# A change to a kernel

A Trainium2 kernel in raw Bass. Each change is traced through the code before it is run; then its result is given, and at the end why.

## The inputs

From the reference program:

~~~python
kernel_name = 'mk_seq_postln_d1_jaxref_r4_d14bf5'
~~~

The reference program's inputs, by name, type and shape:

~~~text
L0_attn_x: float32 [2, 4096, 256]
L0_attn_Wq: float32 [256, 256]
L0_attn_bq: float32 [256]
L0_attn_Wk: float32 [256, 256]
L0_attn_bk: float32 [256]
L0_attn_Wv: float32 [256, 256]
L0_attn_bv: float32 [256]
L0_attn_Wo: float32 [256, 256]
L0_attn_bo: float32 [256]
L0_ffn_W_r: float32 [256, 256]
L0_ffn_W_k: float32 [256, 256]
L0_ffn_W_v: float32 [256, 256]
L0_ffn_mu_r: float32 [256]
L0_ffn_mu_k: float32 [256]
~~~

## The kernel

This version passes the check below. Parts that the changes do not touch are left out, as marked.

~~~python
from contextlib import ExitStack
import concourse.bass as bass
from concourse import mybir
F32 = mybir.dt.float32
BF16 = mybir.dt.bfloat16
F16 = mybir.dt.float16
I32 = mybir.dt.int32
ALU = mybir.AluOpType
ACT = mybir.ActivationFunctionType
NB, L, D, H, DH = 2, 4096, 256, 16, 16
NT = L // 128
U = max(1, min(512, int(0.6 * 512)))
SCALE = 0.25
EPS = 1e-5
A_COLS = (U + 15) // 16
# ... lines 16 to 22 stand in the diff
NE = 10
PVLAG = 6
HEAD0 = [sum(n for _, _, n in GROUPS[:g]) for g in range(len(GROUPS) + 1)]
SEL0 = [21 * g + HEAD0[g] for g in range(len(GROUPS))]
DIGITS = [(30, 1)] + [(s, 3) for s in range(28, -1, -2)]
NP = 2 * NT
XW = 4 * 128 + 16
ONE_BANK = ("flip", "cnt", "cut", "need", "rank1", "rank2", "idx")
def after(engine, semaphore, value):
    if value > 0:
        engine.wait_ge(semaphore, value)
class Seq:
    def __init__(self, semaphore):
        self.semaphore, self.n = semaphore, 0
    def mark(self, instruction):
        instruction.then_inc(self.semaphore, 1)
        self.n += 1
        return self.n
# ... lines 41 to 49 stand in the diff
            b = spare[state["turn"] % len(spare)]
            if b != state["open"]:
                return b
    def tokens(b, fast):
        yield [("xload", b, c) for c in range(4)] + ([("qzero",)] if b == 0 else [])
        if not fast:
            for _ in range(12):
                yield None
        for c in range(8):
            for k in range(2):
                yield [("xt", b, c, k, "C%d" % k if fast else bank())] + ([("xload", b, c + 4)] if k and c < 4 else [])
        yield [("kbar", b, bank())]
    def keys(b, half, fast):
        for c in range(4):
            k = (2 * b + half) * 12 + 2 * c
            for hi in (1, 0):
                bk = state["open"] = bank()
                for part in range(3):
                    yield [("kmm", b, half, c, hi, part, bk)]
                state["open"] = None
            for src in ("kt", "kn"):
                yield [("split", k + (src == "kn"), src, b, half, c, fast)]
                for _ in range(0 if fast else 2):
                    yield []
    def queries(b, half, cs, fast):
        for c in cs:
            k = (2 * b + half) * 12 + 8 + c
            for j in range(2):
                bk = state["open"] = bank()
                for part in range(3):
                    yield [("qmm", b, half, c, j, part, bk)]
                state["open"] = None
# ... lines 82 to 89 left out
    def values(b):
        for t in range(NT):
            for part in range(3):
                if part == 0:
                    bk = state["open"] = bank()
                yield [("val", b, t, part, bk)]
            state["open"] = None
    def select(g):
        n = GROUPS[g][2]
        gaps = 0 if tail[0] else 1
        yield [("sel", g)]
        for _ in range(3 * gaps):
            yield []
        yield [("flip", g, bank())]
        for _ in range(gaps):
            yield []
        for i, (_, w) in enumerate(DIGITS):
            if gaps:
                for j in range(w):
                    yield [("cmp", g, i, j)]
                yield []
            else:
                yield [("cmp", g, i, j) for j in range(w)]
            bk = bank()
            yield [("cnt", g, i, bk), ("digit", g, i, bk)]
        for _ in range(3 * gaps):
            yield []
        yield [("cut", g, bank())]
        for _ in range(3 * gaps):
# ... lines 119 to 121 left out
        for _ in range(4 * gaps):
            yield []
        yield [("rank2", g, bank())]
        yield [("slots", g)]
        for _ in range(3 * gaps):
            yield []
        m = 2 if gaps else 4
        for j in range(0, 16, m):
            yield [("ob", g, j, m)]
        for j in range(0, A_COLS, m):
            yield [("oa", g, j, m)]
        for _ in range(4 * gaps):
            yield []
# ... lines 135 to 155 stand in the diff
            hl, kc = divmod(i, NT)
# ... lines 157 to 169 stand in the diff
            yield step
            if j >= 0 and j % NT == NT - 1:
                yield [("fin", g, j // NT)]
                yield [("otr", g, j // NT, bank()), ("put", g, j // NT)]
                yield []
    def feed(b, late):
        for k in range(NT + 9):
            step = []
            for n in (9, 8, 7, 6, 5, 4, 1, 0, 3, 2):
                t = k - n
                if not 0 <= t < NT:
                    continue
                if n in (2, 6, 7):
                    for f in ("f6", "f6k") if n == 6 else ("f%d" % n,):
                        bk = state["open"] = bank()
                        for part in range(2):
                            yield step + [(f, b, t, part, bk, late)]
                            step = []
                        state["open"] = None
                elif n in (1, 4):
                    step.append(("f%d" % n, b, t, bank(), late))
                else:
                    step.append(("f%d" % n, b, t, late))
                if n == 0:
                    yield step
                    step = []
            if step:
                yield step
    def background():
        yield from queries(0, 0, (2, 3), False)
        yield [("qload", 0, 1)]
        yield from keys(0, 1, False)
        yield from queries(0, 1, range(4), False)
        done.add("p0")
        yield from values(0)
        yield from tokens(1, False)
        for half in range(2):
            yield from keys(1, half, False)
            yield from queries(1, half, range(4), False)
        done.add("p1")
        yield from values(1)
        yield [("vones",)]
        done.add("v1")
        while not set(range(G1)) <= done:
            yield None
# ... lines 215 to 231 stand in the diff
    back, att, sel = background(), attention(), selection()
    hold = 0
    plan += [("head", 0), ("qload", 0, 0), ("azero",)]
    for n in range(NB * H):
        while n == 7 and "p0" not in done or n >= 15 and "p1" not in done:
            plan.extend(next(back) or [])
        if n + 1 < NB * H:
            plan.append(("head", n + 1))
        for p in range(NP):
            plan.append(("main", n * NP + p))
            if n + 1 < NB * H and p == 35:
                plan.append(("qload", n + 1, 0))
            step = next(sel, None) or []
            plan.extend(step)
            if "P" not in spare and any(token[0] in ONE_BANK for token in step):
# ... lines 247 to 249 left out
                continue
            step = next(att, None)
            if step is None:
                step = next(back, None)
            plan.extend(step or [])
        if n + 1 < NB * H:
            plan.append(("qload", n + 1, 1))
        if n + 1 in HEAD0:
            g = HEAD0.index(n + 1) - 1
            plan.append(("cap", g))
# ... lines 260 to 275 stand in the diff
def attention_rwkv(nc, x, Wq, bq, Wk, bk, Wv, bv, Wo, bo, W_r, W_k, W_v, mu_r, mu_k, out):
    ctx = ExitStack()
    with ctx:
        def sb(name, shape, dt=F32):
            return ctx.enter_context(nc.sbuf_tensor(name, shape, dt))
        def sem(name):
            return ctx.enter_context(nc.semaphore(name))
        QSC = nc.dram_tensor("QSC", [NB, 2, D, L], F16, kind="Internal").ap()
        KTC = nc.dram_tensor("KTC", [NB, 2, D, 3 * L // 2], F16, kind="Internal").ap()
        QN, AO = ([nc.dram_tensor(f"{n}{b}", [L, w], F32, kind="Internal").ap() for b in range(NB)]
                  for n, w in (("QN", H * (DH + 1)), ("AO", D)))
        IDX = nc.dram_tensor("IDX", [len(GROUPS), 8, 384], I32, kind="Internal").ap()
        QNr, AOr = ([v.rearrange("n (h d) -> (n h) d", d=d) for v in vs] for vs, d in ((QN, DH + 1), (AO, DH)))
# ... lines 289 to 291 left out
        VF = sb("VF", [128, NT * H * VW + 96], F16)
        VS = VF[:, 0:NT * H * VW].rearrange("p (t h d) -> p t h d", t=NT, d=VW)
# ... lines 294 to 301 left out
        W2 = {n: sb("W_" + n, [128, 2, D]) for n in ("k", "o", "rT", "kT", "vT")}
        WH = {n: (sb(f"W{n}h", [128, 2, D], F16), sb(f"W{n}l", [128, 2, D], F16)) for n in ("k", "q", "v")}
        ident = sb("ident", [128, 128])
        identh = sb("identh", [128, 128], F16)
# ... lines 306 to 308 left out
        bvb = sb("bvb", [128, D])
        bob = sb("bob", [128, D])
        zero = E[0][:, 0:D]
# ... lines 312 to 315 left out
        SCR = sb("SCR", [128, 8768])
# ... lines 317 to 323 left out
        QG = SCR[:, 4608:5016].rearrange("p (k d) -> p k d", d=DH + 1)
        QST = SCR[:, 5400:6936].bitcast(F16).rearrange("p (k d) -> p k d", d=128)
# ... lines 326 to 329 left out
        SB = [sb(f"S{g}", [128, 2, n, 16]) for g, (_, _, n) in enumerate(GROUPS)]
# ... lines 331 to 347 left out
        idxs = [sb(f"idxs{i}", [128, 8, 3], I32) for i in range(len(GROUPS))]
# ... lines 349 to 354 left out
        FF = VF[:, 0:NT * H * VW].bitcast(F32)
        room = [0]
        def ff_tiles(count, w=D):
# ... lines 358 to 361 left out
        faT, fm0, fm1, fk, fk2 = ([c.rearrange("p (k n) -> p k n", k=2) for c in ff_tiles(2)] for _ in range(5))
        fmp = [c.rearrange("p (k n) -> p k n", k=2) for c in ff_tiles(2)]
        x1T = [c.rearrange("p (k n) -> p k n", k=2) for c in ff_tiles(3, 258)]
        fo = [*ff_tiles(2), W2["k"][:, 0, :], W2["k"][:, 1, :]]
        fst = sb("fst", [128, 2, 6])
        fmv = sb("fmv", [128, 4, 2])
        frs = sb("frs", [128, 4, 2])
        CP = ctx.enter_context(nc.psum_tensor("CP", [128, 2, 512], F32))
        BP = ctx.enter_context(nc.psum_tensor("BP", [128, 512], F32))
        PV = ctx.enter_context(nc.psum_tensor("PV", [128, 512], F32))
        DP = ctx.enter_context(nc.psum_tensor("DP", [128, 2, 1024], F32))
# ... lines 373 to 379 stand in the diff
        l_h = [sem(f"l_h{i}") for i in range(2)]
        l_out = [sem(f"l_out{i}") for i in range(4)]
        consts, wsplit, zeroed, ffw_pe, ffw_act = (sem(n) for n in ("consts", "wsplit", "zeroed", "ffw_pe", "ffw_act"))
        vones_pool = sem("vones_pool")
        q_act, q_dve, q_pool = sem("q_act"), sem("q_dve"), sem("q_pool")
        xt_pe, xt_act, xt_dve, kb_pe, kb_dve = (sem(n) for n in ("xt_pe", "xt_act", "xt_dve", "kb_pe", "kb_dve"))
        kp_pe, kp_act, kp_dve = (sem(n) for n in ("kp_pe", "kp_act", "kp_dve"))
        s_hi, s_lo = sem("s_hi"), sem("s_lo")
        qp_pe, qp_act, qt_pe, qt_act, qn_z = (sem(n) for n in ("qp_pe", "qp_act", "qt_pe", "qt_act", "qn_z"))
        val_pe, val_act, val_dve = (sem(n) for n in ("val_pe", "val_act", "val_dve"))
        sc_c, sc_d, ab_full, rowmax, cap = (sem(n) for n in ("sc_c", "sc_d", "ab_full", "rowmax", "cap"))
        sel_thr = sem("sel_thr")
        sel_st, sel_cmp, sel_pe, sel_cnt, sel_m = (sem(n) for n in ("sel_st", "sel_cmp", "sel_pe", "sel_cnt", "sel_m"))
        sel_sl, sel_f, sel_ob, sel_tk, sel_oa, sel_ix = (sem(n) for n in (
            "sel_sl", "sel_f", "sel_ob", "sel_tk", "sel_oa", "sel_ix"))
        arr, ah_pe, ah_act, s_pe, ex_act, el_g, el_d = (sem(n) for n in (
            "arr", "ah_pe", "ah_act", "s_pe", "ex_act", "el_g", "el_d"))
        pv_pe, ot_act, ot_pe, og_dve = (sem(n) for n in ("pv_pe", "ot_act", "ot_pe", "og_dve"))
        f_t0, f_at, f_xb, f_yp, f_y, f_s1, f_r1, f_x1 = (sem(n) for n in (
            "f_t0", "f_at", "f_xb", "f_yp", "f_y", "f_s1", "f_r1", "f_x1"))
        f_t1, f_x1T, f_fmp, f_mx, f_r, f_th, f_k, f_rl, f_sq = (sem(n) for n in (
            "f_t1", "f_x1T", "f_fmp", "f_mx", "f_r", "f_th", "f_k", "f_rl", "f_sq"))
        f_v, f_o1, f_o2, f_s2, f_r2, f_o3, f_z = (sem(n) for n in (
            "f_v", "f_o1", "f_o2", "f_s2", "f_r2", "f_o3", "f_z"))
        ctx.enter_context(nc.allow_non_contiguous_dma(reason="columns, indices and maxima are small"))
        plan = schedule()
        low = {}
        for token in plan:
            if token[0] == "st":
                a = (HEAD0[token[1]] + token[2]) * NT + token[3]
                low[a] = (token[5], 1 + sum(on == token[5] for on, _ in low.values()))
        el_of = {"G": el_g, "D": el_d}
        late_of = {k: i for i, k in enumerate(token[1:3] for token in plan if token[0] == "f4" and token[4])}
# ... lines 413 to 416 left out
        def group_of(n):
            return next(g for g in range(len(GROUPS)) if HEAD0[g] <= n < HEAD0[g + 1])
        block = ctx.enter_context(nc.Block())
        @block.tensor
        def _(pe):
            owed = {}
            def claim(bank):
                banks = {"D0": ("D0", "D00", "D01"), "D1": ("D1", "D10", "D11"), "D00": ("D00", "D0"), "D01": ("D01", "D0"),
                         "D10": ("D10", "D1"), "D11": ("D11", "D1")}.get(bank, (bank,))
# ... lines 426 to 433 left out
            def ffw():
                for i, n in enumerate(fraw):
                    src = fraw[n][0][:, 0:512].rearrange("p (k c) -> p k c", k=2)
                    o = claim("C%d" % (i % 2))
                    if i == 0:
                        pe.wait_ge(l_w, W_ALL)
# ... lines 440 to 467 left out
            def kmm(b, half, c, hi, part, bank):
# ... lines 469 to 473 left out
                r = products(o.rearrange("p (j n) -> p j n", j=4), "k", slice(4 * cc, 4 * cc + 4), slice(128 * half, 128 * half + 128), True, part)
# ... lines 475 to 477 left out
            def qmm(b, half, c, j, part, bank):
# ... lines 479 to 482 left out
                r = products(o.rearrange("p (j n) -> p j n", j=4), "q", slice(4 * cc, 4 * cc + 4), slice(128 * half, 128 * half + 128), True, part)
# ... lines 484 to 492 left out
            def val(b, t, part, bank):
# ... lines 494 to 497 left out
                r = products(o[:, 0:D], "v", t, slice(0, D), False, part)
# ... lines 499 to 501 left out
            def main(p):
# ... lines 503 to 514 left out
                o = claim("D%d" % u)
# ... lines 516 to 518 left out
                owed["D%d" % u] = ((rowmax, p + 1),)
            def flip(g, bank):
                rows = 16 * GROUPS[g][2]
# ... lines 522 to 528 left out
            def cnt(g, i, bank):
                rows, w = 16 * GROUPS[g][2], DIGITS[i][1]
# ... lines 531 to 535 left out
            def cut(g, bank):
                rows = 16 * GROUPS[g][2]
# ... lines 538 to 542 left out
            def masks(g):
                n = GROUPS[g][2]
                return [m[:].rearrange("p t h -> p (t h)")[:, 0:NT * n].rearrange("p (t h) -> p t h", h=n)
                        for m in (msk, msk2, msk3)]
            def need_(g, bank):
                n = GROUPS[g][2]
# ... lines 549 to 554 left out
            def prefix(g, o, m):
                n = GROUPS[g][2]
# ... lines 557 to 571 left out
            def idx(g, h, bank):
                n = GROUPS[g][2]
                o = claim(bank)
                if h == 0:
                    pe.wait_ge(sel_tk, 16 * (g + 1))
                    pe.wait_ge(sel_oa, A_COLS * (g + 1))
                for j in range(NT):
                    i = pe.matmul(o[0:A_COLS, 0:16], OA[:, :, n * j + h], OB[:, :, n * j + h], start=j == 0,
                                  stop=j == NT - 1)
                i.then_inc(sel_pe, 1)
                owed[bank] = ((sel_ix, HEAD0[g] + h + 1),)
            def qt(g, hl, bank):
                hx = HEAD0[g] + hl
# ... lines 585 to 592 stand in the diff
                o = claim(bank)
                if kc == 0:
                    pe.wait_ge(consts, 2)
                    pe.wait_ge(l_a[hx % 2], 64 * (hx // 2 + 1))
                    pe.wait_ge(ah_act, hx + 1)
                pe.matmul(o[:, 0:U], KA[hx % 2][:, 128 * kc:128 * kc + 128], QT[hx % 2][:, 0:U], start=True,
                          stop=True).then_inc(s_pe, 1)
                owed[bank] = ((ex_act, hx * NT + kc + 1),)
            def pv(g, hl, kc):
                hx = HEAD0[g] + hl
                a, h = hx * NT + kc, hx % H
                if kc == 0:
                    claim("P")
                    pe.wait_ge(val_dve, 32 * (hx // H + 1))
                    if hx // H:
# ... lines 608 to 610 left out
                v = V[hx // H][0][:, (kc * H + h) * VW:(kc * H + h) * VW + 128]
                pe.matmul(PV[:, 0:U], v, EH[a % NE], start=kc == 0, stop=False)
                pe.matmul(PV[:, 0:U], v, EL[a % NE], start=False,
                          stop=kc == NT - 1).then_inc(pv_pe, 1)
                owed["P"] = ((ot_act, hx + 1),)
            def otr(g, hl, bank):
                hx = HEAD0[g] + hl
                o = claim(bank)
                pe.wait_ge(ot_act, hx + 1)
                for c in range(3):
                    r = pe.transpose(o[:, 64 * c:64 * c + 2 * DH + 1], OT[hx % 2][:, 128 * c:128 * c + 128],
                                     ident[0:2 * DH + 1, 0:2 * DH + 1])
                r.then_inc(ot_pe, 1)
                owed[bank] = ((og_dve, hx + 1),)
# ... lines 625 to 630 left out
            def product(o, a, w, c):
                return pe.matmul(o[:, 0:D], a[:, c, :], w[:, c, :], start=c == 0, stop=c == 1)
# ... lines 633 to 676 left out
            stages = dict(xt=xt, kbar=kbar, ffw=ffw, kmm=kmm, qmm=qmm, qtr=qtr, val=val, main=main, flip=flip, cnt=cnt, cut=cut, need=need_, rank1=rank1,
                          rank2=rank2, idx=idx, qt=qt, st=st, pv=pv, otr=otr, f1=f1, f2=f2, f4=f4, f6=f6, f6k=f6k, f7=f7)
            for stage, *args in plan:
# ... lines 680 to 682 left out
        def _(act):
            seq = Seq(q_act)
# ... lines 685 to 729 left out
            def qtr(b, half, c, j, bank):
                qm = (2 * b + half) * 4 + c
                act.wait_ge(qn_z, 1)
                after(act, l_q, 16 * qm)
# ... lines 734 to 736 left out
            def val(b, t, part, bank):
# ... lines 738 to 742 left out
                act.mul(V[b][1][:, t, :, 0:DH], BANK[bank][:, 0:D].rearrange("p (h d) -> p h d", d=DH),
# ... lines 744 to 749 left out
            def flip(g, bank):
                rows = 16 * GROUPS[g][2]
# ... lines 752 to 755 left out
            def qt(g, hl, bank):
                hx = HEAD0[g] + hl
                after(act, s_pe, NT * (hx - 1))
                act.wait_ge(ah_pe, hx + 1)
                act.copy(QT[hx % 2][:, 0:U], BANK[bank].bitcast(F16)[:, 0:U]).then_inc(ah_act, 1)
            def st(g, hl, kc, bank, on):
                a = (HEAD0[g] + hl) * NT + kc
                if a == 0:
                    act.wait_ge(l_z, 32)
# ... lines 765 to 767 left out
            def fin(g, hl):
                hx = HEAD0[g] + hl
                after(act, ot_pe, hx - 1)
                act.wait_ge(consts, 2)
                act.wait_ge(pv_pe, NT * (hx + 1))
                act.copy(OT[hx % 2][:, 0:U], PV[0:2 * DH + 1, 0:U]).then_inc(ot_act, 1)
# ... lines 774 to 778 left out
            def f4(b, t, bank, late):
# ... lines 780 to 785 left out
                q = seq.mark(act.copy(x1T[k % 3][:, :, 1:129], sv))
# ... lines 787 to 794 left out
            def f6(b, t, part, bank, late):
# ... lines 796 to 800 left out
                act.activation(fr[k % 2], BANK[bank][:, 0:D], ACT.Tanh, scale=0.5).then_inc(f_th, 1)
# ... lines 802 to 812 left out
            stages = dict(xt=xt, ffw=ffw, kmm=kmm, split=split, qmm=qmm, qtr=qtr, val=val, main=main, flip=flip, qt=qt, st=st, fin=fin,
                          f1=f1, f4=f4, f6=f6, f6k=f6k)
            for stage, *args in plan:
# ... lines 816 to 818 left out
        def _(dve):
            seq = Seq(q_dve)
# ... lines 821 to 826 left out
            def kbar(b, bank):
                q = seq.mark(dve.reduce_sum(xbar[:], xpart[:], mybir.AxisListType.X))
                dve.wait_ge(q_dve, q)
                dve.tensor_scalar(xbar[:], xbar[:], 1.0 / L, None, ALU.mult).then_inc(kb_dve, 1)
# ... lines 831 to 833 left out
                q = seq.mark(dve.tensor_tensor(cols[:, KB], BANK[bank][:, 0:2], cols[:, BK], ALU.add))
                dve.wait_ge(q_dve, q)
                dve.tensor_tensor(cols[:, SH], cols[:, BK], cols[:, KB], ALU.subtract).then_inc(kb_dve, 1)
            def kmm(b, half, c, hi, part, bank):
                if part == 2 and not hi:
# ... lines 839 to 842 left out
                    dve.tensor_scalar(kt[:, 0:512], BANK[bank][:, 0:512], cols[:, SH.start + half:SH.start + half + 1], None,
                                      ALU.add).then_inc(kp_dve, 1)
            def split(k, src, b, half, c, fast):
                if not fast:
                    return
                if src == "kn":
                    after(dve, l_s[k % 2], 32 * (k // 2))
                    dve.wait_ge(s_lo, k)
                    dve.tensor_scalar(sp2[k % 2][1][:, 0:512], sp2[1 - k % 2][1][:, 512:1024], -1.0, None,
                                      ALU.mult).then_inc(s_lo, 1)
# ... lines 853 to 855 left out
            def val(b, t, part, bank):
# ... lines 857 to 860 left out
                dve.scalar_tensor_tensor(out=V[b][1][:, t, :, DH:2 * DH], in0=sv, scalar=1.0 / WS, in1=V[b][1][:, t, :, 0:DH],
                                         op0=ALU.mult, op1=ALU.subtract).then_inc(val_dve, 1)
            def main(p):
                n, t, u = p // NP, p // 2 % NT, p % 2
                g = group_of(n)
                hl = n - HEAD0[g]
# ... lines 867 to 871 left out
                dve.tensor_tensor_reduce(out=JK[p % 2][:], in0=BANK["D%d" % u], in1=AB[p % 3][:], scale=1.0,
                                         scalar=-3.0e38, op0=ALU.add, op1=ALU.max,
                                         accum_out=SPr[:, t, hl, u:u + 1]).then_inc(rowmax, 1)
            def capture(g):
                n = GROUPS[g][2]
                dve.wait_ge(rowmax, NP * HEAD0[g + 1])
# ... lines 878 to 888 left out
            def sel(g):
                after(dve, sel_pe, SEL0[g] - HEAD0[g] + HEAD0[g - 1] - 3 if g else 0)
                last[0] = seq.mark(dve.memset(best[:, 0, 0:1], 0.0))
            def cmp(g, i, j):
# ... lines 893 to 905 left out
            def digit(g, i, bank):
# ... lines 907 to 910 left out
                dve.scalar_tensor_tensor(out=old[:, 1:1 + w], in0=BANK[bank][0:rows, 0:w], scalar=float(U),
                                         in1=limits[0:rows, 0:w], op0=ALU.is_ge, op1=ALU.mult).then_inc(sel_cnt, 1)
# ... lines 913 to 917 left out
                dve.wait_ge(q_dve, seq.mark(r))
                last[0] = seq.mark(dve.tensor_tensor(test[0:rows, 0:3], new[:, 0:1].bitcast(I32).broadcast_to([rows, 3]),
                                                     steps[0:rows, i + 1, :], ALU.bitwise_or))
            def cut(g, bank):
                n, _, (m1, m2, *_) = views(g)
# ... lines 923 to 929 left out
            def need_(g, bank):
                n = GROUPS[g][2]
                dve.wait_ge(sel_pe, SEL0[g] + 19)
                dve.tensor_scalar(need[:, 0:n], BANK[bank][:, 0:n], -1.0, float(U), ALU.mult, ALU.add).then_inc(sel_m, 1)
            def rank1(g, bank):
                n, _, (m1, m2, m3, *_) = views(g)
                dve.wait_ge(sel_m, 5 * g + 3)
                dve.wait_ge(sel_pe, SEL0[g] + 20)
                q = seq.mark(dve.tensor_tensor(m3, BANK[bank][:, 0:NT * n].rearrange("p (t h) -> p t h", h=n),
                                               need[:, 0:n].unsqueeze(1).broadcast_to([128, NT, n]), ALU.is_le))
                dve.wait_ge(q_dve, q)
                q = seq.mark(dve.tensor_tensor(m3, m3, m2, ALU.mult))
                dve.wait_ge(q_dve, q)
                dve.tensor_tensor(m3, m3, m1, ALU.add).then_inc(sel_m, 1)
            def rank2(g, bank):
                n, (_, _, m3f, sf, *_), _ = views(g)
                dve.wait_ge(sel_pe, SEL0[g] + 21)
                dve.tensor_tensor(sf, BANK[bank][:, 0:NT * n], m3f, ALU.mult).then_inc(sel_m, 1)
            def slots(g):
                n, (_, _, _, sf, si, bi), _ = views(g)
                dve.wait_ge(sel_m, 5 * g + 5)
                after(dve, sel_f, g)
                q = seq.mark(dve.tensor_scalar(si, sf, -1.0, None, ALU.add))
                dve.wait_ge(q_dve, q)
                q = seq.mark(dve.tensor_scalar(bi, si, 15, None, ALU.bitwise_and))
                dve.wait_ge(q_dve, q)
                dve.tensor_scalar(si, si, 4, None, ALU.arith_shift_right).then_inc(sel_sl, 1)
            def ob(g, j0, m):
                n = GROUPS[g][2]
# ... lines 959 to 966 left out
            def oa(g, j0, m):
                n = GROUPS[g][2]
                for j in range(j0, j0 + m):
                    dve.tensor_scalar(OA[:, j, 0:NT * n], fa[:, 0:NT * n], float(j), None, ALU.is_equal).then_inc(sel_oa, 1)
            def idx(g, h, bank):
                after(dve, l_i, 64 * g)
                dve.wait_ge(sel_tk, 16 * (g + 1))
                dve.wait_ge(sel_pe, SEL0[g] + 22 + h)
                dve.scalar_tensor_tensor(out=idw[:, h, :], in0=BANK[bank][0:A_COLS, 0:16], scalar=16.0, in1=hoff[:, h, :],
                                         op0=ALU.mult, op1=ALU.add).then_inc(sel_ix, 1)
            def st(g, hl, kc, bank, on):
                if on == "D":
                    a = (HEAD0[g] + hl) * NT + kc
# ... lines 980 to 982 left out
            def otr(g, hl, bank):
                hx = HEAD0[g] + hl
                sv = BANK[bank][:, 0:192].rearrange("p (c d) -> p c d", c=3)
                dve.wait_ge(ot_pe, hx + 1)
                after(dve, og_dve, hx)
                dve.reciprocal(rec[:], sv[:, :, 2 * DH])
                q = seq.mark(dve.tensor_copy(osum[:], sv[:, :, 0:DH]))
                dve.wait_ge(q_dve, q)
                q = seq.mark(dve.tensor_tensor(osum[:], osum[:], sv[:, :, DH:2 * DH], ALU.add))
                dve.wait_ge(q_dve, q)
                after(dve, l_o[hx % 2], 48 * (hx // 2))
                dve.tensor_tensor(OG[hx % 2][:], osum[:], rec[:].unsqueeze(2).broadcast_to([128, 3, DH]),
                                  ALU.mult).then_inc(og_dve, 1)
            folded = {}
            def stats(src, i, q, done, count):
                if i in folded:
                    dve.wait_ge(*folded[i])
                n = seq.mark(dve.bn_stats(fst[:, i, :], src))
                dve.wait_ge(q_dve, n)
                dve.bn_aggr(fmv[:, q, :], fst[:, i, :]).then_inc(done, 1)
                folded[i] = (done, count)
            def f2(b, t, part, bank, late):
# ... lines 1005 to 1011 left out
                dve.tensor_tensor(fh[j], BANK[bank][:, 0:D], fx[k % 3], ALU.add).then_inc(f_y, 1)
                dve.wait_ge(f_y, k + 1)
                stats(fh[j], j, j, f_s1, k + 1)
            def f3(b, t, late):
                if late:
# ... lines 1017 to 1021 left out
                    dve.tensor_scalar(fx1[k % 4], fh[j], fmv[:, j, 0:1], frs[:, j, 0:1], ALU.subtract,
                                      ALU.mult).then_inc(f_x1, 1)
            def f5(b, t, late):
                if late:
# ... lines 1026 to 1031 left out
                    for m, ca in enumerate((MR, MK)):
                        fm = (fm0, fm1)[m][k % 2]
                        for c in range(2):
                            i = dve.scalar_tensor_tensor(out=fm[:, c, :], in0=cur[:, c, :],
                                                         scalar=cols[:, ca.start + c:ca.start + c + 1],
                                                         in1=fmp[m][:, c, :], op0=ALU.mult, op1=ALU.add)
                    i.then_inc(f_mx, 1)
            def f7(b, t, part, bank, late):
# ... lines 1040 to 1045 left out
                dve.scalar_tensor_tensor(out=fo[k % 4], in0=fr[k % 2], scalar=1.0, in1=BANK[bank][:, 0:D], op0=ALU.add,
                                         op1=ALU.mult).then_inc(f_o1, 1)
                if late:
                    dve.wait_ge(f_o1, k + 1)
                    dve.tensor_tensor(fo[k % 4], fo[k % 4], fx1[k % 4], ALU.add).then_inc(f_o2, 1)
# ... lines 1051 to 1055 left out
            def f9(b, t, late):
                if late:
# ... lines 1058 to 1060 left out
                    dve.tensor_scalar(fo[k % 4], fo[k % 4], fmv[:, q, 0:1], frs[:, q, 0:1], ALU.subtract,
                                      ALU.mult).then_inc(f_o3, 1)
            stages = dict(xt=xt, kbar=kbar, kmm=kmm, split=split, val=val, main=main, cap=capture, sel=sel, cmp=cmp,
                          digit=digit, cut=cut, need=need_, rank1=rank1, rank2=rank2, slots=slots, ob=ob, oa=oa, idx=idx,
                          st=st, otr=otr, f2=f2, f3=f3, f5=f5, f7=f7, f8=f8, f9=f9)
            for stage, *args in plan:
# ... lines 1067 to 1069 left out
        def _(pool):
            seq = Seq(q_pool)
            def dup(o, v):
                return pool.tensor_scalar(o, v, 1.0, 0.0, ALU.mult, ALU.add)
            def setup():
# ... lines 1075 to 1077 left out
                q = seq.mark(pool.memset(halfc[:], -0.5))
                pool.wait_ge(q_pool, q)
                pool.affine_select(out=ident[:], in_=ident[:], compare_op=ALU.not_equal, fill=1.0, base=0,
                                   pattern=[[-1, 128]], channel_multiplier=1)
                q = seq.mark(pool.affine_select(out=trib[:], in_=onesb[:], compare_op=ALU.is_ge, fill=0.0, base=0,
                                                pattern=[[1, 128]], channel_multiplier=-1))
                pool.wait_ge(q_pool, q)
                pool.tensor_copy(identh[:], ident[:]).then_inc(consts, 1)
                pool.iota(tokc[:], pattern=[[128, NT]], base=-L // 2, channel_multiplier=1,
                          allow_small_or_imprecise_dtypes=True)
                for i in range(2):
                    q = seq.mark(pool.memset(OT[i][:], 1.0))
                pool.wait_ge(q_pool, q)
                pool.memset(KA[0][64:128, :], MC)
                q = seq.mark(pool.memset(KA[1][64:128, :], MC))
                pool.wait_ge(q_pool, q)
                pool.memset(VF[:, NT * H * VW:], 0.0)
# ... lines 1095 to 1098 left out
                q = seq.mark(pool.affine_select(out=same[:], in_=onesb[:].rearrange("p (j q) -> p j q", q=16),
                                                compare_op=ALU.is_ge, fill=0.0, base=0, pattern=[[-16, 8], [0, 16]],
                                                channel_multiplier=1))
                pool.wait_ge(q_pool, q)
# ... lines 1103 to 1105 left out
                pool.wait_ge(l_w, W_ALL)
                for n, sc in (("k", WS / 2), ("q", WS), ("v", WS)):
                    w, (wh, wl) = wraw[n], WH[n]
                    pool.wait_ge(q_pool, seq.mark(pool.tensor_scalar(w, w, sc, 0.0, ALU.mult, ALU.add)))
                    pool.wait_ge(q_pool, seq.mark(pool.tensor_copy(wh[:], w)))
                    pool.tensor_tensor(wl[:], w, wh[:], ALU.subtract).then_inc(wsplit, 1)
                pool.tensor_scalar(cols[:, BK], cols[:, BK], WS / 2, None, ALU.mult)
                pool.tensor_scalar(cols[:, BQ], cols[:, BQ], WS, None, ALU.mult)
                pool.tensor_scalar(cols[:, MR1], cols[:, MR], -1.0, 1.0, ALU.mult, ALU.add)
                pool.tensor_scalar(cols[:, MK1], cols[:, MK], -1.0, 1.0, ALU.mult, ALU.add).then_inc(wsplit, 1)
            def vones():
                pool.wait_ge(val_pe, NT * NB)
# ... lines 1118 to 1120 left out
            def split(k, src, b, half, c, fast):
# ... lines 1122 to 1125 left out
                if src == "kn":
                    h2, l2 = sp2[1 - k % 2]
                    pool.wait_ge(s_lo, k)
                    pool.tensor_scalar(hi[:, 0:512], h2[:, 512:1024], -1.0, 0.0, ALU.mult, ALU.add).then_inc(s_hi, 1)
                    pool.tensor_scalar(lo[:, 0:512], l2[:, 512:1024], -1.0, 0.0, ALU.mult, ALU.add).then_inc(s_lo, 1)
# ... lines 1131 to 1140 left out
            def slots(g):
                n = GROUPS[g][2]
# ... lines 1143 to 1146 left out
                after(pool, sel_ix, HEAD0[g])
                pool.wait_ge(q_pool, seq.mark(pool.iota(hoff[:], pattern=[[1, 8], [0, 16]],
                                                        base=16 * (L // 2) + GROUPS[g][1], channel_multiplier=0)))
            def ob(g, j0, m):
                n = GROUPS[g][2]
                tk = tokc[:].unsqueeze(2).broadcast_to([128, NT, n])
                for j in range(j0, j0 + m):
                    v = OB[:, j, 0:NT * n].rearrange("p (t h) -> p t h", h=n)
                    pool.wait_ge(sel_ob, 16 * g + j + 1)
                    pool.tensor_tensor(v, v, tk, ALU.mult).then_inc(sel_tk, 1)
            def qgzero():
                pool.wait_ge(l_s[0], 32 * 24)
                pool.wait_ge(l_s[1], 32 * 24)
                pool.wait_ge(l_q, 16 * 16)
                pool.wait_ge(xt_pe, 32)
# ... lines 1162 to 1194 stand in the diff
                if on == "G":
                    a = (HEAD0[g] + hl) * NT + kc
                    after(pool, pv_pe, a - NE + 1)
                    pool.wait_ge(ex_act, a + 1)
                    pool.tensor_tensor(EL[a % NE], E[a % NE][:], EH[a % NE], ALU.subtract).then_inc(el_g, 1)
            def put(g, hl):
                hx = HEAD0[g] + hl
                b, h = divmod(hx, H)
                i = hx % 2
                ixf = idxs[g][:].rearrange("p h c -> p (h c)")
                bv3 = bvb[:, DH * h:DH * h + DH].unsqueeze(1).broadcast_to([128, 3, DH])
                pool.wait_ge(og_dve, hx + 1)
                pool.wait_ge(q_pool, seq.mark(pool.tensor_tensor(OG[i][:], OG[i][:], bv3, ALU.add)))
                pool.wait_ge(l_z, 32)
                for c, (_, w) in enumerate(CH):
                    k = 3 * hl + c
                    pool.indirect_dma_start(
                        out=AOr[b], out_offset=bass.IndirectOffsetOnAxis(ap=ixf[0:w, k:k + 1], axis=0),
                        in_=OG[i][0:w, c, :], in_offset=None).then_inc(l_o[i], 16)
            def rstd(q, late):
                v, r = fmv[:, q, :], frs[:, q, :]
                pool.wait_ge(q_pool, seq.mark(pool.tensor_scalar(r[:, 0:1], v[:, 1:2], EPS, None, ALU.add)))
                i = pool.tensor_tensor(r[:, 0:1], r[:, 0:1], halfc[:], ALU.pow)
                if not late:
                    pool.wait_ge(q_pool, seq.mark(i))
                    pool.wait_ge(q_pool, seq.mark(pool.tensor_tensor(r[:, 1:2], v[:, 0:1], r[:, 0:1], ALU.mult)))
                    i = pool.tensor_scalar(r[:, 1:2], r[:, 1:2], -1.0, 0.0, ALU.mult, ALU.add)
                return i
            def f1(b, t, bank, late):
                k = NT * b + t
                if t == 0:
                    after(pool, f_o3, NT * b)
                    pool.wait_ge(pv_pe, NT * H)
                    pool.memset(x1T[k % 3][:, :, 0:1], 0.0).then_inc(f_z, 1)
                pool.wait_ge(l_f[k % 3], 32 * (k // 3 + 1))
                pool.tensor_tensor(fx[k % 3], fx[k % 3], bob[:], ALU.add).then_inc(f_xb, 1)
# ... lines 1231 to 1237 left out
            def f3(b, t, late):
                if not late:
# ... lines 1240 to 1244 left out
                    pool.tensor_scalar(fx1[k % 4], fh[k % 2], r[:, 0:1], r[:, 1:2], ALU.mult, ALU.add).then_inc(f_x1, 1)
            def f5(b, t, late):
# ... lines 1247 to 1253 left out
                for m, (ca, cb) in enumerate(((MR, MR1), (MK, MK1))):
                    fm = (fm0, fm1)[m][k % 2]
                    for c in range(2):
                        pool.tensor_scalar(fmp[m][:, c, :], prv[:, c, :], cols[:, cb.start + c:cb.start + c + 1], 0.0,
                                           ALU.mult, ALU.add)
                        i = pool.tensor_scalar(fm[:, c, :], cur[:, c, :], cols[:, ca.start + c:ca.start + c + 1], 0.0,
                                               ALU.mult, ALU.add)
                    pool.wait_ge(q_pool, seq.mark(i))
                    i = pool.tensor_tensor(fm, fm, fmp[m], ALU.add)
                i.then_inc(f_mx, 1)
            def f6k(b, t, part, bank, late):
                if part == 0:
                    return
                if not late:
# ... lines 1268 to 1270 left out
                    pool.tensor_tensor(fk2[k % 2], fk[k % 2], fk[k % 2], ALU.mult).then_inc(f_sq, 1)
            def f7(b, t, part, bank, late):
                if part == 0:
                    return
                if not late:
                    k = NT * b + t
                    pool.wait_ge(f_o1, k + 1)
                    pool.tensor_tensor(fo[k % 4], fo[k % 4], fx1[k % 4], ALU.add).then_inc(f_o2, 1)
# ... lines 1279 to 1283 left out
            def f9(b, t, late):
                if not late:
# ... lines 1286 to 1288 left out
                    pool.tensor_scalar(fo[k % 4], fo[k % 4], r[:, 0:1], r[:, 1:2], ALU.mult, ALU.add).then_inc(f_o3, 1)
            stages = dict(vones=vones, qzero=qzero, split=split, slots=slots, ob=ob, qgzero=qgzero, gath=gath, arr=arrange,
                          st=st, put=put, f1=f1, f2=f2, f3=f3, f5=f5, f6k=f6k, f7=f7, f8=f8, f9=f9)
            setup()
            for stage, *args in plan:
# ... lines 1294 to 1296 left out
        def _(sp):
            def setup():
                for d, w in ((wraw["k"], Wk), (wraw["q"], Wq), (wraw["v"], Wv), (W2["o"][:], Wo)):
                    sp.dma_start(d, w.rearrange("(k p) n -> p k n", p=128)).then_inc(l_w, 16)
                for buf, w in fraw.values():
                    sp.dma_start(buf[:, 0:512].rearrange("p (k c) -> p k c", k=2),
                                 w.rearrange("(k p) c -> p k c", p=128)).then_inc(l_w, 16)
                for c, v in ((BQ, bq), (BK, bk), (MR, mu_r), (MK, mu_k)):
                    for k in range(2):
                        sp.dma_start(cols[:, c.start + k:c.start + k + 1],
                                     v[128 * k:128 * k + 128].unsqueeze(1)).then_inc(l_w, 16)
                for d, v in ((bvb, bv), (bob, bo)):
                    sp.dma_start(d[:], v.partition_broadcast(128)).then_inc(l_w, 16)
# ... lines 1310 to 1316 left out
            def azero():
                sp.wait_ge(zeroed, 1)
                for b in range(NB):
                    sp.dma_start(AO[b].rearrange("(t p) c -> p t c", p=128),
                                 zero.unsqueeze(1).broadcast_to([128, NT, D])).then_inc(l_z, 16)
            def split(k, src, b, half, c, fast):
                i = k % 2
                hs = slice(128 * half, 128 * half + 128)
# ... lines 1325 to 1334 left out
            def qstore(b, half, c):
                qm = (2 * b + half) * 4 + c
                sp.wait_ge(qt_act, 2 * qm + 2)
                sp.dma_start(QN[b][1024 * c:1024 * c + 1024, 136 * half:136 * half + 136].rearrange("(j p) c -> p j c", p=128),
                             qn.rearrange("p j h d -> p j (h d)")).then_inc(l_q, 16)
            def head(n):
                b, h = divmod(n, H)
                i = n % 2
                hr = slice(16 * h, 16 * h + 16)
# ... lines 1344 to 1352 left out
            def qload(n, c):
                b, h = divmod(n, H)
                cs = slice(2048 * c, 2048 * c + 2048)
# ... lines 1356 to 1365 left out
            def sel(g):
                b, h0, n = GROUPS[g]
                sp.wait_ge(l_q, 128 * (b + 1))
                sp.wait_ge(cap, g + 1)
                for h in range(n):
                    c0 = (h0 + h) * (DH + 1) + DH
                    for u in range(2):
                        sp.dma_start(QN[b][2048 * u:2048 * u + 2048, c0:c0 + 1].rearrange("(t p) o -> p t o", p=128),
                                     SB[g][:, u, h, :].unsqueeze(2)).then_inc(l_m, 16)
            def ixdma(g):
                n = GROUPS[g][2]
                sp.wait_ge(sel_ix, HEAD0[g + 1])
                sp.dma_start(IDX[g, 0:n, 0:16 * A_COLS].rearrange("h (a b) -> a h b", b=16), idw[:, 0:n, :]).then_inc(l_i, 16)
# ... lines 1379 to 1386 stand in the diff
                for r, m in enumerate(KORD):
                    sp.dma_start(KA[hx % 2][16 * r:16 * r + 16, :], KTC[b, m, hr, 0:L]).then_inc(l_a[hx % 2], 16)
            def f0(b, t, late):
                k = NT * b + t
                i = k % 3
                if t == 0:
                    for s in l_o:
                        sp.wait_ge(s, 48 * (H // 2) * (b + 1))
                    sp.wait_ge(pv_pe, NT * H)
                    after(sp, f_o3, NT * b)
# ... lines 1397 to 1404 left out
            stages = dict(xload=xload, azero=azero, split=split, qstore=qstore, head=head, qload=qload, sel=sel, ixdma=ixdma, ka=ka, f0=f0, f9=f9)
            first = [args for stage, *args in plan if stage == "xload"][:4]
# ... lines 1407 to 1409 left out
            for stage, *args in plan:
                if stage in stages and not (stage == "xload" and args in first):
                    stages[stage](*args)
            for s in l_out:
                sp.wait_ge(s, 16 * NB * NT // 4)
_INS = ['L0_attn_x', 'L0_attn_Wq', 'L0_attn_bq', 'L0_attn_Wk', 'L0_attn_bk', 'L0_attn_Wv', 'L0_attn_bv',
        'L0_attn_Wo', 'L0_attn_bo', 'L0_ffn_W_r', 'L0_ffn_W_k', 'L0_ffn_W_v', 'L0_ffn_mu_r', 'L0_ffn_mu_k']
def kernel(**inputs):
    import numpy as np
    import concourse.bacc as bacc
    from concourse.bass_utils import run_bass_kernel_spmd as run
    nc = bacc.Bacc("TRN2", target_bir_lowering=False, num_devices=1)
    arrays, args = {}, []
    for name in _INS:
        a = np.ascontiguousarray(inputs[name])
        arrays[f"in_{name}"] = a
        args.append(nc.dram_tensor(f"in_{name}", a.shape, F32, kind="ExternalInput").ap())
    out = nc.dram_tensor("out_0", (NB, L, D), F32, kind="ExternalOutput").ap()
# ... lines 1428 to 1430 left out
~~~

## The check

Each version is built for the chip and then run in the instruction-level simulator with its race detector on. The run must end, and the outputs must be finite and agree with the reference within bounds. A version can fail by a data race, a semaphore race, a deadlock, NaN or inf, wrong values, a read of memory that it has not written, or a refusal by the build. The simulator fills memory that was never written with NaN and refuses most reads of bytes that still belong to an earlier tile. The race detector takes semaphore waits and drains, with what follows from them, as order. Queue order serves between TensorE's matmuls and transposes, except in the row-tile case below; on another engine it does not order a compute instruction's write after an earlier compute instruction's read, whatever the distance. It also counts as data races, when nothing orders them, two engines on one PSUM bank and 32-partition quadrant, reads included; two matmuls from different row tiles of one tiling mode into one bank and quadrant; and two Pool instructions in which different Q7 cores both read or both write the same 16 partitions, the cores being counted from each operand's start partition. A wait on an engine's compute instruction covers its earlier compute instructions. Most reads of SBUF or PSUM bytes last written under another tensor's name are refused, padding included.

## Change 1, to the kernel above

~~~diff
--- before.py
+++ after.py
@@ -16,7 +16,7 @@
 CH = [(0, 128), (128, 128), (256, U - 256)]
 KORD = [0, 1, 0, 1]
 QORD = [0, 0, 1, 1]
-GROUPS = [(0, 0, 8), (0, 8, 5), (0, 13, 3), (1, 0, 5), (1, 5, 5), (1, 10, 4), (1, 14, 2)]
+GROUPS = [(0, 0, 8), (0, 8, 5), (0, 13, 3), (1, 0, 5), (1, 5, 5), (1, 10, 3), (1, 13, 3)]
 G1 = 3
 WS = 64.0
 MC = 512.0
@@ -41,9 +41,10 @@
 def schedule():
     plan = []
     spare = ["B", "P", "D00", "D01", "D10", "D11"]
-    state = {"turn": 0, "open": None}
+    state = {"turn": 0, "open": None, "search": False}
     tail = [False]
     done = set()
+    ahead = {}
     def bank():
         while True:
             state["turn"] += 1
@@ -135,21 +136,25 @@
         for h in range(n):
             yield [("idx", g, h, bank())]
         yield [("ixdma", g)]
+    def prelude(g):
+        n = GROUPS[g][2] if tail[0] else 1
+        gaps = 0 if tail[0] else 1
+        yield [("ka", 0), ("qgzero",)] if g == 0 else []
+        for h in range(n):
+            yield [("gath", g, h)]
+        for _ in range(5 * gaps):
+            yield []
+        for h in range(n):
+            yield [("arr", g, h)]
+        for _ in range(4 * gaps):
+            yield []
+        ahead[g] = n
     def attend(g):
         n = GROUPS[g][2]
-        gaps = 0 if tail[0] else 1
-        yield [("ka", g, 0)] + ([("qgzero",)] if g == 0 else [])
-        for _ in range(5 * gaps):
-            yield None
-        yield [("gath", g, 0)]
-        for _ in range(4 * gaps):
-            yield None
-        yield [("arr", g, 0)]
-        for _ in range(4 * gaps):
-            yield None
         while state["open"]:
             yield None
-        spare.remove("P")
+        if "P" in spare:
+            spare.remove("P")
         total = NT * n
         for i in range(total + PVLAG):
             step = []
@@ -157,13 +162,13 @@
             if i < total:
                 if kc == 0:
                     step.append(("qt", g, hl, "C0"))
-                    if hl + 1 < n:
-                        step.append(("ka", g, hl + 1))
-                if kc == 10 and hl + 1 < n:
+                    if HEAD0[g] + hl + 1 < NB * H:
+                        step.append(("ka", HEAD0[g] + hl + 1))
+                if kc == 10 and ahead[g] <= hl + 1 < n:
                     step.append(("gath", g, hl + 1))
-                if kc == 18 and hl + 1 < n:
+                if kc == 18 and ahead[g] <= hl + 1 < n:
                     step.append(("arr", g, hl + 1))
-                step.append(("st", g, hl, kc, bank(), "D" if tail[0] and kc % 2 else "G"))
+                step.append(("st", g, hl, kc, bank(), "D" if tail[0] and kc % 2 and not state["search"] else "G"))
             j = i - PVLAG
             if j >= 0:
                 step.append(("pv", g, j // NT, j % NT))
@@ -215,17 +220,20 @@
         yield from feed(0, False)
     def attention():
         for g in range(len(GROUPS)):
-            while ("s", g) not in done or (g == G1 and "v1" not in done):
+            while g not in ahead or (g == G1 and "v1" not in done):
                 yield None
             yield from attend(g)
-            spare.append("P")
+            if g + 1 not in ahead:
+                spare.append("P")
             done.add(g)
     def selection():
         for g in range(len(GROUPS)):
             while ("c", g) not in done or "p1" not in done:
                 yield None
+            state["search"] = True
             yield from select(g)
-            done.add(("s", g))
+            state["search"] = False
+            yield from prelude(g)
     for step in (*tokens(0, True), [("ffw",)], *keys(0, 0, True), *queries(0, 0, (0, 1), True)):
         plan.extend(step)
     spare[2:] = []
@@ -260,16 +268,17 @@
             done.add(("c", g))
     tail[0] = True
     plan.append(("tail",))
-    spare += ["D00", "D01", "D10", "D11"]
+    spare += ["D00", "D01", "D10", "D11", "C1"]
     while not set(range(len(GROUPS))) <= done:
-        s = next(sel, None)
-        plan.extend(s or [])
-        for _ in range(1 if s else 2):
+        step = next(sel, None) or []
+        plan.extend(step)
+        for _ in range(2 if step and step[0][0] == "cmp" else 1):
             plan.extend(next(att, None) or [])
-        plan.extend(next(back, None) or [])
+        if "P" in spare or not state["search"]:
+            plan.extend(next(back, None) or [])
     for step in back:
         plan.extend(step)
-    spare += ["C0", "C1"]
+    spare.append("C0")
     for step in feed(1, True):
         plan.extend(step)
     return plan
@@ -373,7 +382,8 @@
         BANK = {"C0": CP[:, 0, :], "C1": CP[:, 1, :], "B": BP[:], "P": PV[:], "D0": DP[:, 0, :], "D1": DP[:, 1, :],
                 "D00": DP[:, 0, 0:512], "D01": DP[:, 0, 512:1024], "D10": DP[:, 1, 0:512], "D11": DP[:, 1, 512:1024]}
         BQ, BK, MR, MK, SH, MR1, MK1, KB = (slice(2 * i, 2 * i + 2) for i in range(8))
-        l_w, l_z, l_m, l_i, l_g, l_q = (sem(n) for n in ("l_w", "l_z", "l_m", "l_i", "l_g", "l_q"))
+        l_w, l_z, l_m, l_i, l_q = (sem(n) for n in ("l_w", "l_z", "l_m", "l_i", "l_q"))
+        l_g = [sem(f"l_g{i}") for i in range(4)]
         l_s, l_k, l_o, l_a = ([sem(f"{n}{i}") for i in range(2)] for n in ("l_s", "l_k", "l_o", "l_a"))
         l_x = [sem(f"l_x{i}") for i in range(4)]
         l_f = [sem(f"l_f{i}") for i in range(3)]
@@ -585,8 +595,8 @@
                 o = claim(bank).bitcast(F16)
                 pe.wait_ge(arr, hx + 1)
                 for c, (a, w) in enumerate(CH[:2]):
-                    pe.transpose(o[:, a:a + w], QST[0:w, 3 * hl + c, :], identh[0:w, 0:w])
-                pe.transpose(o[:, 256:256 + CH[2][1] + 1], QST[0:52, 3 * hl + 2, :], identh[0:52, 0:52]).then_inc(ah_pe, 1)
+                    pe.transpose(o[:, a:a + w], QST[0:w, 3 * (hx % 8) + c, :], identh[0:w, 0:w])
+                pe.transpose(o[:, 256:256 + CH[2][1] + 1], QST[0:52, 3 * (hx % 8) + 2, :], identh[0:52, 0:52]).then_inc(ah_pe, 1)
                 owed[bank] = ((ah_act, hx + 1),)
             def st(g, hl, kc, bank, on):
                 hx = HEAD0[g] + hl
@@ -1162,33 +1172,36 @@
                 pool.wait_ge(s_lo, 48)
                 pool.memset(QG, 0.0)
                 pool.wait_ge(q_pool, seq.mark(pool.memset(QST, 0.0)))
-            arranged = [0]
+            arranged = []
             def gath(g, h):
                 b = GROUPS[g][0]
+                hx = HEAD0[g] + h
                 ixf = idxs[g][:].rearrange("p h c -> p (h c)")
                 if h == 0:
                     pool.wait_ge(l_i, 64 * (g + 1))
                     pool.wait_ge(l_m, 32 * HEAD0[g + 1])
-                    after(pool, q_pool, arranged[0])
+                if hx >= 8:
+                    pool.wait_ge(q_pool, arranged[hx - 8])
                 for c, (_, w) in enumerate(CH):
                     k = 3 * h + c
                     pool.indirect_dma_start(
-                        out=QG[0:w, k, :], out_offset=None, in_=QNr[b],
-                        in_offset=bass.IndirectOffsetOnAxis(ap=ixf[0:w, k:k + 1], axis=0)).then_inc(l_g, 16)
+                        out=QG[0:w, 3 * (hx % 8) + c, :], out_offset=None, in_=QNr[b],
+                        in_offset=bass.IndirectOffsetOnAxis(ap=ixf[0:w, k:k + 1], axis=0)).then_inc(l_g[hx % 4], 16)
             def arrange(g, h):
-                a = slice(3 * h, 3 * h + 3)
+                hx = HEAD0[g] + h
+                a = slice(3 * (hx % 8), 3 * (hx % 8) + 3)
                 q = QG[:, a, 0:DH]
                 z = [QST[:, a, 16 * k:16 * k + 16] for k in range(4)]
                 m, mr = QG[:, a, DH], MH[:, a]
                 mz = [QST[:, a, 64 + k] for k in range(2)]
-                pool.wait_ge(l_g, 48 * (HEAD0[g] + h + 1))
-                after(pool, ah_pe, HEAD0[g])
+                pool.wait_ge(l_g[hx % 4], 48 * (hx // 4 + 1))
+                after(pool, ah_pe, hx - 7)
                 pool.wait_ge(q_pool, seq.mark(dup(z[0], q)))
                 dup(z[1], z[0])
                 pool.wait_ge(q_pool, seq.mark(pool.tensor_tensor(z[2], q, z[0], ALU.subtract)))
                 dup(z[3], z[2])
-                arranged[0] = seq.mark(pool.tensor_scalar(mr, m, -0.5 / MC, 0.0, ALU.mult, ALU.add))
-                pool.wait_ge(q_pool, arranged[0])
+                arranged.append(seq.mark(pool.tensor_scalar(mr, m, -0.5 / MC, 0.0, ALU.mult, ALU.add)))
+                pool.wait_ge(q_pool, arranged[hx])
                 pool.wait_ge(q_pool, seq.mark(pool.tensor_copy(mz[0], mr)))
                 pool.tensor_tensor(mz[1], mr, mz[0], ALU.subtract).then_inc(arr, 1)
             def st(g, hl, kc, bank, on):
@@ -1379,8 +1392,7 @@
                 sp.wait_ge(l_i, 64 * g + 16)
                 for c, (a0, w) in enumerate(CH):
                     sp.dma_start(idxs[g][0:w, 0:n, c], IDX[g, 0:n, a0:a0 + w].rearrange("h s -> s h")).then_inc(l_i, 16)
-            def ka(g, hl):
-                hx = HEAD0[g] + hl
+            def ka(hx):
                 b, h = divmod(hx, H)
                 hr = slice(16 * h, 16 * h + 16)
                 after(sp, s_pe, NT * (hx - 1))
~~~

### Trace

1. Hunks in order.
- GROUPS: the last two become `(1, 10, 3), (1, 13, 3)`. HEAD0 = 0, 8, 13, 16, 21, 26, 29, 32.
- `schedule`: adds `search` and the dict `ahead`.
- New `prelude(g)` takes over first gathers and arranges. `attend` loses them, and P is removed only if present.
- `ka` takes a global head and is issued one head ahead, across groups. "D" stays off during search.
- `attention`/`selection`: `ahead` replaces ("s", g); P may stay out of `spare`.
- Tail loop: C1 joins `spare`, with new pacing.
- `l_g` becomes four semaphores.
- `qt`, `gath`, `arrange`: slots go by hx % 8; `arranged` becomes a list.
- SP `ka(hx)`.

2. Shapes. `U` = 307, A_COLS = 20, CH widths 128, 128, 51. QG spans 408 words = 24 × 17, and QST 1536 words = 3072 F16 = 24 × 128. Slots `3 * (hx % 8) + c` reach 23. Piece c keeps its residue, so row 51 of every c = 2 slot is never gathered into and stays zero from `memset(QG, 0.0)`, as `QST[0:52, ...]` needs. Three-head groups already exist (group 2). Three more semaphores bring the printed total to roughly 110 of the 256 on the core, of which some are reserved.

3. Does the list order hold? `arranged.append(...)` is followed by `arranged[hx]`, and the counts on `arr` and `l_g` also assume arranges in head order. If `prelude(g+1)` emitted its arrange before `attend(g)` emitted its last one, the index would fail or a wait would hang. The plan has to be timed.

4. Selection length without gaps removed, n = 5: sel 1+3, flip 1+1, first digit 3, fifteen digits of 5, so 84; then 3, cut, 3, need and rank1 (lines 119 to 121 partly unseen, taken as two yields plus a loop body), 4, rank2, slots, 3, ob 8, oa 10, 4, idx 5, ixdma: about 130. Prelude: gath near 132, arr near 138, `ahead` near 143. For n = 8 add 3; for n = 3 subtract 2.
`attend` takes 32n + 6 steps plus 3 per finished head: 286, 181 and 111 for n = 8, 5, 3. Its last arrange is emitted at about 228, 123 and 53.

5. Start times in steps of `p`, 64 per head. Background reaches p1 after some 410 to 440 steps (lines 82 to 89 unseen), about head 7, so select(0) starts at its capture, 512.
- att(0) starts near 658, and its arr(0,7) comes near 886 plus some skips. select(1) starts at 832, its gath near 964. In order.
- att(1) starts near 975; arr(1,4) near 1098 plus about 20 skips. select(2) starts at 1024, gath near 1154. In order, margin about 35.
- att(2) ends before select(3) starts at 1344.
- att(3) starts near 1487; select(4) at 1664, gath near 1796, after arr(3,4) near 1610.
- att(4) starts near 1807; arr(4,4) near 1930 plus about 41. In order.
- att(5) starts near 2033. The tail starts at 2048 with about 15 of its steps done; arr(5,2) is about 38 steps on. Tail select(6) emits about 16 cmp steps at two attention steps each and some 35 others, so about 67 attention steps pass before gath(6,0). In order.
Every append is therefore in head order on this count, though the margins depend on the unseen lines.

6. Can two gathers share one `l_g` in flight? The DMA page of the Trainium skill warns that two DMAs in flight on one semaphore can let a wait pass early. Gather hx+4 is the next user of `l_g[hx % 4]`. Normal preludes gather one head, and `attend` arranges each head eight steps after its gather. Only group 6 is pre-gathered in the tail: heads 29, 30, 31 on semaphores 1, 2, 3. Earlier users 25, 26, 27 were arranged earlier on Pool, each behind `pool.wait_ge(l_g[hx % 4], 48 * (hx // 4 + 1))`. For hx = 30 that is 48 × 8 = 384, with users 2, 6, …, 30, eight of 48. The count is exact.

7. Slot reuse. QG slot of hx is last read by head hx−8 up to the marked `tensor_scalar`; `pool.wait_ge(q_pool, arranged[hx - 8])` comes before the DMA is issued. For hx < 8, `qgzero` waits on the QST memset, which covers the earlier QG one. QST is rewritten after `after(pool, ah_pe, hx - 7)`, i.e. after transpose hx−8. MH: head hx−8's last read is the instruction that raises `arr`, which PE awaits before that transpose, so the same wait closes it. For hx = 8, 16, 29 the needed `qt` 0, 8, 21 stands earlier in the plan, so no wait cycle.

8. `l_m`: could group g+1's maxima meet gath(g)'s wait `32 * HEAD0[g + 1]`? SP issues sel(g+1) after `cap` g+1, and capture waits `rowmax` for all mains. PE's `qt(g, 0)` waits `arr`, which follows the Pool wait; mains later on PE follow it. So the order holds if qt(g,0) precedes the last main before cap(g+1): 975 against 1024 for g = 1, 1807 against 1856 for g = 4, about 2033 against 2048 for g = 5. The last depends on att(4): 1807 + 181 + 45 skipped steps = 2033. It holds.

9. `ka`. Head 0 is issued in prelude(0), head hx+1 at kc = 0 of hx; each exactly once up to 31, by `HEAD0[g] + hl + 1 < NB * H`. KA's buffer is freed by `after(sp, s_pe, NT * (hx - 1))`, and those `st` had waited the earlier `l_a` count, so increments do not mix. Does ka(16) read KTC[1] too soon? It comes near step 1280, after SP's head(16) at about 960; head's waits (1344 to 1352) are unseen, but p1 and its stores lie far earlier and qgzero waits `l_s` at 768.

10. Banks. While P is out, `spare` is only B until the tail. An endless `bank()` needs an open B while another asks. Background runs only when attention yields None, and `attend` starts after `while state["open"]`. In the tail there are six others. Can attend(6) wait on an open bank while background is held? Background is held only when P is out and `search` is true; `ahead[6]` is set after search is cleared, so background moves. C1's earlier users are xt, ffw and main, whose owed waits `claim` takes; attention's `qt` uses C0 alone.

11. "D" off during search: the token carries the engine, and `low` is built from the plan, so the `el_of` counts follow. The removal of ("s", g) takes no wait with it; gath keeps `l_i` at 64(g+1).

12. No fault was found. The riskiest new access is the gather into a rotating QG slot ahead of the group boundary, closed by `pool.wait_ge(q_pool, arranged[hx - 8])`. The remaining risk is schedule order (steps 5 and 8), which rests on counts with margins of 35 to 40 steps. Forecast: the version should pass.

Verdict before the run: it passes the check (chance of passing: 80 in 100).

### Result

The version passed the check. It also gave the right result on a Trainium2 chip.

## Why change 1 passed

A near version failed with a semaphore race:

~~~text
SemaphoreRace: Pool (I-57040) waits for semaphore $104 l_g >= 624, which can be met by Pool (I-56996) (incremented it to 592), Pool (I-56999) (incremented it to 608), Pool (I-57002) (incremented it to 624) and also by Pool (I-57017) (incremented it to 640), Pool (I-57020) (incremented it to 656), Pool (I-57023) (incremented it to 672): on hardware the wait may pass after either.
~~~

From that version to this one:

~~~diff
--- before.py
+++ after.py
@@ -383,5 +383,6 @@
                 "D00": DP[:, 0, 0:512], "D01": DP[:, 0, 512:1024], "D10": DP[:, 1, 0:512], "D11": DP[:, 1, 512:1024]}
         BQ, BK, MR, MK, SH, MR1, MK1, KB = (slice(2 * i, 2 * i + 2) for i in range(8))
-        l_w, l_z, l_m, l_i, l_g, l_q = (sem(n) for n in ("l_w", "l_z", "l_m", "l_i", "l_g", "l_q"))
+        l_w, l_z, l_m, l_i, l_q = (sem(n) for n in ("l_w", "l_z", "l_m", "l_i", "l_q"))
+        l_g = [sem(f"l_g{i}") for i in range(4)]
         l_s, l_k, l_o, l_a = ([sem(f"{n}{i}") for i in range(2)] for n in ("l_s", "l_k", "l_o", "l_a"))
         l_x = [sem(f"l_x{i}") for i in range(4)]
@@ -1186,5 +1187,5 @@
                     pool.indirect_dma_start(
                         out=QG[0:w, 3 * (hx % 8) + c, :], out_offset=None, in_=QNr[b],
-                        in_offset=bass.IndirectOffsetOnAxis(ap=ixf[0:w, k:k + 1], axis=0)).then_inc(l_g, 16)
+                        in_offset=bass.IndirectOffsetOnAxis(ap=ixf[0:w, k:k + 1], axis=0)).then_inc(l_g[hx % 4], 16)
             def arrange(g, h):
                 hx = HEAD0[g] + h
@@ -1194,5 +1195,5 @@
                 m, mr = QG[:, a, DH], MH[:, a]
                 mz = [QST[:, a, 64 + k] for k in range(2)]
-                pool.wait_ge(l_g, 48 * (HEAD0[g] + h + 1))
+                pool.wait_ge(l_g[hx % 4], 48 * (hx // 4 + 1))
                 after(pool, ah_pe, hx - 7)
                 pool.wait_ge(q_pool, seq.mark(dup(z[0], q)))
~~~

The weakest place is the gather's completion semaphore. `prelude(g)` now issues the first gather of a group while `attend` still works on the previous one, so two heads' gathers can be outstanding together. The passing version keeps them apart with `.then_inc(l_g[hx % 4], 16)` and `pool.wait_ge(l_g[hx % 4], 48 * (hx // 4 + 1))`.

The near version used one `l_g`. Its wait for 624 is 48 × 13, the arrange of head 12, the last of group 1. Increments 592, 608 and 624 belong to head 12's three gathers; 640, 656 and 672 (I-57017, I-57020, I-57023) to head 13, group 2's first. All six stand before the wait, I-57040, so head 13's completions could fill head 12's count. The deciding rule is in the message and in the skill's DMA page: two transfers in flight that are awaited separately, with nothing ordering the later one's increments after the earlier one's, here two heads' gathers, need separate semaphores.

Now head 12 counts on semaphore 0 to 192 and head 13 on semaphore 1. Head 16, the next on semaphore 0, is gathered only after group 3's capture. Before the change the single `l_g` was protected because `attend` issued each group's first gather itself, after the previous group's last arrange. No chip run of the near version is shown.

The trace in hindsight. The forecast was right. Step 6 decided it with the per-semaphore count, but its list of overlapping gathers is incomplete. That normal preludes gather one head, and that only group 6 is pre-gathered in the tail, is true; it misses that a prelude's gather can be outstanding beside one of `attend`'s, as those of heads 12 and 13 are by the message.

Step 5's "margin about 35" after "gath near 1154" is false: head 13's gather stands before head 12's arrange, although the arranges themselves stay in order. Step 12's "margins of 35 to 40 steps" falls with it. That timing rested on left-out lines, including the background length. Step 10's "six others" is five while P is out. The counts of steps 2, 4, 6 and 7 hold.

The pass settles the arrange order and the `l_m` order of step 8 for this plan; its margins stay unproved.

To carry over. When a change issues a gather ahead of the previous group's last arrange, list which gathers can be outstanding at each wait, and check that no two that are awaited separately and whose increments are unordered share a completion semaphore, instead of relying on an estimated schedule margin.
